# A change to a kernel

A Trainium2 kernel in Tile for eight cores. Each change is traced through the code before it is run; then its result is given, and at the end why.

## The inputs

From the reference program:

~~~python
kernel_name = 'mk_decoder_postln_d1_seqx_r8_cc8c5e'
~~~

The reference program's inputs, by name, type and shape, before any split over the cores:

~~~text
x: bfloat16 [32, 64, 256]
ctx_2048: bfloat16 [32, 64, 256]
L0_attn_w_project: bfloat16 [768, 256]
L0_attn_w_out: bfloat16 [256, 256]
L0_xattn_Wq: bfloat16 [64, 64]
L0_xattn_bq: bfloat16 [64]
L0_xattn_Wk: bfloat16 [64, 64]
L0_xattn_bk: bfloat16 [64]
L0_xattn_Wv: bfloat16 [64, 64]
L0_xattn_bv: bfloat16 [64]
L0_xattn_Wo: bfloat16 [64, 64]
L0_xattn_bo: bfloat16 [64]
L0_ffn_w1: bfloat16 [1024, 256]
L0_ffn_b1: bfloat16 [1024]
L0_ffn_ln_g: bfloat16 [1024]
L0_ffn_ln_b: bfloat16 [1024]
L0_ffn_w2: bfloat16 [256, 1024]
L0_ffn_b2: bfloat16 [256]
~~~

## The kernel

This version passes the check below.

~~~python
import math
import numpy as np
import ml_dtypes
import concourse.bass as bass
import concourse.tile as tile
from concourse import mybir
F32 = mybir.dt.float32
BF = mybir.dt.bfloat16
F16 = mybir.dt.float16
ACT = mybir.ActivationFunctionType
ALU = mybir.AluOpType
AX = mybir.AxisListType
EPS = 1e-5
MAGIC = 1536.0
WMAGIC = 192.0
SH = ("core_a", "core_b", "hbm")
def input_shard_spec():
    return {"x": (SH, None, None), "ctx_2048": (SH, None, None)}
def _consts():
    a = np.zeros((128, 192), np.float32)
    a[:, 0:128] = np.eye(128)
    k = np.arange(128) % 64
    a[:, 128:192] = np.where(k[:, None] > np.arange(64)[None, :], -1e9, 0.0)
    c = np.zeros((128, 512), np.float32)
    kc = 8
    inv = 1.0 / 10000.0 ** (np.arange(0, kc, 2, dtype=np.float32) / kc)
    f = np.arange(256, dtype=np.float32)[:, None] * inv[None, :].astype(np.float32)
    pos = np.concatenate([f, f], axis=-1)
    cos, sin = np.cos(pos).T, np.sin(pos).T
    c[:, 0:256] = np.tile(np.concatenate([cos, sin, cos, sin]), (4, 1))
    c[:, 256:512] = np.tile(np.concatenate([cos, cos, sin, sin]), (4, 1))
    R = np.zeros((8, 8), np.float32)
    for i in range(4):
        R[i, i + 4] = -1.0
        R[i + 4, i] = 1.0
    I8 = np.eye(8, dtype=np.float32)
    e = np.zeros((64, 640), np.float32)
    for h in range(8):
        for blk, (mq, mk) in enumerate([(I8, I8), (R, I8), (I8, R), (R, R)]):
            e[8 * h:8 * h + 8, 32 * h + 8 * blk:32 * h + 8 * blk + 8] = mq.T
            e[8 * h:8 * h + 8, 256 + 32 * h + 8 * blk:256 + 32 * h + 8 * blk + 8] = mk.T
    e[:, 512:576] = np.eye(64)
    e[:, 576:640] = np.eye(64)
    return [v.astype(ml_dtypes.bfloat16) for v in (a, c, e)]
def _constf():
    c = np.zeros((128, 4), np.float32)
    par = (np.arange(128) // 16) % 2
    c[:, 0] = par == 0
    c[:, 1] = par == 1
    c[:, 2] = -0.5
    return c
FLOOR = 1e-5 * math.sqrt(EPS)
def kernel(tc, ins, outs):
    nc = tc.nc
    out = outs[0][:, :, :]
    ins = {k: v[tuple(slice(None) for _ in v.shape)] for k, v in ins.items()}
    V, S, G, PE = nc.vector, nc.scalar, nc.gpsimd, nc.tensor
    ca, cc_, ce = _consts()
    ca_d = nc.inline_tensor(ca, name="kconst_a")
    cc_d = nc.inline_tensor(cc_, name="kconst_c")
    ce_d = nc.inline_tensor(ce, name="kconst_e")
    cf_d = nc.inline_tensor(_constf(), name="kconst_f")
    with tc.sbuf_pool(name="wp", bufs=1) as wp, \
         tc.sbuf_pool(name="work", bufs=2) as wk:
        def sb(name, shape, dt=BF):
            return wp.tile(shape, dt, name=name)
        ring = [0]
        def psS(dt=F32, n=1024, k=None):
            if k is None:
                k = ring[0] % 3
                ring[0] += 1
            return pools[0].tile([128, n], dt, name="psS%d" % k, tag="S%d" % k, bufs=1)
        def psm(shape, dt=F32, tag="M"):
            return pools[0].tile(shape, dt, name="ps" + tag, tag=tag, bufs=1)
        pools = [None]
        xs = sb("xs", [128, 2, 256])
        wpj = sb("wpj", [128, 6, 256])
        wou = sb("wou", [128, 2, 256])
        ca = sb("ca", [128, 192])
        ct = sb("ct", [128, 512])
        ce = sb("ce", [64, 640])
        cf = sb("cf", [128, 4], F32)
        cx = sb("cx", [128, 2, 256])
        wq = sb("wq", [64, 4, 64])
        bi = sb("bi", [64, 4])
        w1 = sb("w1", [128, 8, 256])
        w2 = sb("w2", [128, 2, 1024])
        b1z = sb("b1z", [128, 1024])
        lg = sb("lg", [128, 1024])
        lb = sb("lb", [128, 1024])
        b2 = sb("b2", [128, 256])
        SP = nc.sync
        wpv = ins["L0_attn_w_project"].rearrange("(c p) d -> p c d", p=128)
        SP.dma_start(out=ca[:], in_=ca_d[:, :])
        S.dma_start(out=wpj[:, 0:4], in_=wpv[:, 0:4])
        SP.dma_start(out=xs[:], in_=ins["x"].flatten_outer_dims().rearrange("(p q) d -> q p d", q=128))
        S.dma_start(out=wpj[:, 4:6], in_=wpv[:, 4:6])
        nc.scalar.preload_act_table_set("natural_log_exp_and_others")
        SP.dma_start(out=cf[:], in_=cf_d[:, :])
        SP.dma_start(out=ce[:], in_=ce_d[:, :])
        SP.dma_start(out=wou[:], in_=ins["L0_attn_w_out"].rearrange("(c p) d -> p c d", p=128))
        SP.dma_start(out=cx[:], in_=ins["ctx_2048"].flatten_outer_dims().rearrange("(p q) d -> q p d", q=128))
        SP.dma_start(out=ct[:], in_=cc_d[:, :])
        SP.dma_start(out=w1[:], in_=ins["L0_ffn_w1"].rearrange("(c p) d -> p c d", p=128))
        SP.dma_start(out=w2[:], in_=ins["L0_ffn_w2"].rearrange("(c p) d -> p c d", p=128))
        for i, n in ((1, "Wk"), (0, "Wq"), (2, "Wv"), (3, "Wo")):
            G.dma_start(out=wq[:, i, :], in_=ins["L0_xattn_" + n])
        with nc.allow_non_contiguous_dma(reason="bias columns"):
            for i, n in ((1, "bk"), (0, "bq"), (2, "bv"), (3, "bo")):
                G.dma_start(out=bi[:, i:i + 1], in_=ins["L0_xattn_" + n].unsqueeze(1))
        ident, maskn = ca[:, 0:128], ca[:, 128:192]
        trq, trk = ct[:, 0:256], ct[:, 256:512]
        eqk = [ce[:, 0:256], ce[:, 256:512]]
        dup64 = ce[:, 512:640]
        mh = cf[:, 2:3]
        vab = sb("vab", [128, 2, 2, 16, 17])
        wxT = sb("wxT", [128, 2, 2, 256])
        wbd = sb("wbd", [128, 2, 128])
        dz = [sb("dz%d" % p, [128, 128]) for p in range(2)]
        v9 = [sb("v9_%d" % p, [128, 2, 2, 8, 9]) for p in range(2)]
        onesf = sb("onesf", [128, 128], F32)
        wrm = sb("wrm", [128, 512])
        V.memset(wrm[:], 0.0)
        V.memset(vab[:], 0.0)
        for p in range(2):
            V.memset(vab[0:64, p, 0, :, 16:17], 1.0)
            V.memset(vab[64:128, p, 1, :, 16:17], 1.0)
        V.memset(wxT[:], 0.0)
        V.memset(wbd[:], 0.0)
        for p in range(2):
            G.memset(v9[p][:, :, :, :, 8:9], 1.0)
        G.memset(b1z[:].bitcast(F32), 0.0)
        G.memset(onesf[:], 1.0)
        for p in range(2):
            G.memset(dz[p][:], 0.0)
        SP.dma_start(out=b1z[0:1, :], in_=ins["L0_ffn_b1"].unsqueeze(0))
        SP.dma_start(out=lg[:], in_=ins["L0_ffn_ln_g"].partition_broadcast(128))
        SP.dma_start(out=lb[:], in_=ins["L0_ffn_ln_b"].partition_broadcast(128))
        SP.dma_start(out=b2[:], in_=ins["L0_ffn_b2"].partition_broadcast(128))
        xT = [sb("xT%d" % p, [128, 2, 128]) for p in range(2)]
        wpT = sb("wpT", [128, 2, 768])
        woT = sb("woT", [128, 2, 256])
        qT = [[sb("qT%d%d" % (p, e), [128, 2, 128]) for e in range(2)] for p in range(2)]
        kT = [sb("kT%d" % p, [128, 2, 128]) for p in range(2)]
        PT = [sb("PT%d" % p, [128, 4, 4, 64]) for p in range(2)]
        rc = sb("rc", [128, 96], F32)
        rcs = rc[:, 0:32].rearrange("p (a h o) -> p a h o", a=2, o=1)
        rcx = rc[:, 32:96].rearrange("p (a b t h o) -> p a b t h o", a=2, b=2, t=2, o=1)
        x1 = [sb("x1_%d" % p, [128, 256]) for p in range(2)]
        sts = {}
        def masks(p):
            sts[p] = [psm([128, 256], tag="B%d" % j) for j in range(4)]
            for j in range(4):
                PE.matmul(sts[p][j][:].rearrange("k (a q) -> k a q", a=4), ident,
                          maskn.unsqueeze(1).to_broadcast([128, 4, 64]), start=True, stop=False, skip_group_check=True)
        def trans4(dst, src):
            for dh in range(2):
                for c in range(2):
                    PE.transpose(dst[:, dh, c * 128:(c + 1) * 128], src[:, c, dh * 128:(dh + 1) * 128], ident)
        def x_trans(p, dst):
            for dh in range(2):
                PE.transpose(dst[:, dh, :], xs[:, p, dh * 128:(dh + 1) * 128], ident)
            V.tensor_copy(xT[p][:], dst)
        def proj(p, o_, b0):
            for c in range(2):
                for dh in range(2):
                    PE.matmul(o_[:, c, :], wpT[:, dh, b0 + c * 128:b0 + (c + 1) * 128], xT[p][:, dh, :], start=dh == 0, stop=dh == 1)
        def proj_v(p, o_):
            for dh in range(2):
                PE.matmul(o_, xT[p][:, dh, :], wpT[:, dh, 512:768], start=dh == 0, stop=dh == 1)
            cp = V.tensor_copy if p == 0 else S.copy
            cp(vab[0:64, p, 0, :, 0:16], o_[0:64].rearrange("q (h c) -> q h c", c=16))
            cp(vab[64:128, p, 1, :, 0:16], o_[64:128].rearrange("q (h c) -> q h c", c=16))
        def scores(p):
            for c in range(2):
                for par in range(2):
                    for bb in range(2):
                        for j in range(4):
                            o = (c * 2 + par) * 64
                            PE.matmul(sts[p][j][64 * bb:64 * bb + 64, o:o + 64],
                                      kT[p][32 * j:32 * j + 32, c, 64 * bb:64 * bb + 64],
                                      qT[p][par][32 * j:32 * j + 32, c, 64 * bb:64 * bb + 64],
                                      start=False, stop=True, skip_group_check=True)
            for j in range(4):
                S.activation(PT[p][:, j].rearrange("k a q -> k (a q)"), sts[p][j][:], ACT.Exp, scale=0.25)
        def layernorm(o, s, nm):
            st6 = wk.tile([128, 6], F32, name=nm + "_st")
            mv = wk.tile([128, 2], F32, name=nm + "_mv")
            ve = wk.tile([128, 1], F32, name=nm + "_ve")
            rs = wk.tile([128, 1], F32, name=nm + "_rs")
            V.bn_stats(st6[:], s)
            V.bn_aggr(mv[:], st6[:])
            V.tensor_scalar(ve[:], mv[:, 1:2], EPS, None, ALU.add)
            G.tensor_tensor(rs[:], ve[:], mh, ALU.pow)
            yield
            V.tensor_scalar(o, s, mv[:, 0:1], rs[:], ALU.subtract, ALU.mult)
            return mv, rs
        def self_tail(p, tags="MMM"):
            o = psm([128, 16, 17], tag=tags[0])
            for h in range(16):
                c, j, par = h // 8, (h % 8) // 2, h % 2
                for bb in range(2):
                    PE.matmul(o[64 * bb:64 * bb + 64, h], PT[p][:, j, c * 2 + par, :], vab[:, p, bb, h], start=True, stop=True)
            yield
            att = wk.tile([128, 16, 16], BF, name="att")
            V.reciprocal(rcs[:, p], o[:, :, 16:17])
            V.tensor_tensor(att[:], o[:, :, 0:16], rcs[:, p].to_broadcast([128, 16, 16]), ALU.mult)
            yield
            af = att[:].rearrange("q h c -> q (h c)")
            t = psm([128, 2, 128], BF, tag=tags[1])
            for dh in range(2):
                PE.transpose(t[:, dh, :], af[:, dh * 128:(dh + 1) * 128], ident)
            aT = wk.tile([128, 2, 128], BF, name="aT")
            V.tensor_copy(aT[:], t[:])
            yield
            t = psm([128, 256], tag=tags[2])
            for dh in range(2):
                PE.matmul(t[:], aT[:, dh, :], woT[:, dh, :], start=dh == 0, stop=dh == 1)
            s1 = wk.tile([128, 256], F32, name="s1")
            V.tensor_tensor(s1[:], t[:], xs[:, p, :], ALU.add)
            yield from layernorm(x1[p][:], s1[:], "ln1")
        bx = sb("bx", [128, 5], F32)
        bvd = sb("bvd", [128, 1])
        KS = [[sb("KS%d%d" % (p, g), [128, 2, 256]) for g in range(2)] for p in range(2)]
        QS = [[sb("QS%d%d" % (p, g), [128, 2, 256]) for g in range(2)] for p in range(2)]
        def cross_wx(i, t):
            for half in range(2):
                PE.matmul(t[64 * half:64 * half + 64, :], wq[:, i, :], eqk[i], start=True, stop=True)
            S.copy(wxT[0:64, i, 0, :], t[0:64, :])
            S.copy(wxT[64:128, i, 1, :], t[64:128, :])
        def cross_wbd(t):
            for i in range(2):
                for half in range(2):
                    PE.matmul(t[64 * half:64 * half + 64, i, :], wq[:, 2 + i, :], ident[0:64, 0:64], start=True, stop=True)
            S.copy(wbd[0:64, :, 0:64], t[0:64])
            S.copy(wbd[64:128, :, 64:128], t[64:128])
        def cross_bias(t):
            for i in range(2):
                for g in range(2):
                    PE.matmul(t[:, 2 * i + g:2 * i + g + 1], eqk[i][:, g * 128:(g + 1) * 128], bi[:, i:i + 1], start=True, stop=True)
            PE.matmul(t[:, 4:5], dup64, bi[:, 2:3], start=True, stop=True)
            S.copy(bx[:, 0:4], t[:, 0:4])
            S.copy(bvd[:], t[:, 4:5])
        def cross_bias_o(t):
            PE.matmul(t[:], wbd[:, 1, :], bvd[:], start=True, stop=False)
            PE.matmul(t[:], dup64, bi[:, 3:4], start=False, stop=True)
            V.tensor_copy(bx[:, 4:5], t[:])
        def rope_mm(t, i, g, src):
            for bb in range(2):
                PE.matmul(t[:, bb, :], wxT[:, i, bb, g * 128:(g + 1) * 128], src, start=True, stop=True)
        def ks_stt(p, g, t):
            V.scalar_tensor_tensor(KS[p][g][:], t, bx[:, 2 + g:3 + g], trk.unsqueeze(1).to_broadcast([128, 2, 256]), ALU.add, ALU.mult)
        def ks_evac(p, g, t):
            kb = wk.tile([128, 2, 256], BF, name="kb")
            S.activation(kb[:], t, ACT.Identity, bias=bx[:, 2 + g:3 + g])
            G.tensor_tensor(KS[p][g][:], kb[:], trk.unsqueeze(1).to_broadcast([128, 2, 256]), ALU.mult)
        def qs_evac(p, g, t, bbs=(0, 1)):
            for bb in bbs:
                V.scalar_tensor_tensor(QS[p][g][:, bb, :], t[:, bb, :], bx[:, g:g + 1], trq, ALU.add, ALU.mult)
        def v_mm(p, t):
            for sc in range(2):
                PE.matmul(t[:, sc].rearrange("p b c -> p (b c)"), cx[:, p, sc * 128:(sc + 1) * 128], wbd[:, 0, :], start=True, stop=True)
        def v_evac(p, t):
            V.tensor_copy(v9[p][:, :, :, :, 0:8].rearrange("s k b h c -> s (k b) h c"), t[:].rearrange("s k b (h c) -> s (k b) h c", c=8))
        isq = 1.0 / math.sqrt(8.0)
        on = [sb("on%d" % p, [128, 256]) for p in range(2)]
        ont = [sb("ont%d" % p, [128, 2, 2, 8, 8]) for p in range(2)]
        x2 = [sb("x2_%d" % p, [128, 256]) for p in range(2)]
        accs = {}
        sct, pts = {}, {}
        def unit(u):
            return u // 8, u // 4 % 2, 2 * (u % 2), u // 2 % 2
        def scores_x(u):
            p, bb, j0, g = unit(u)
            sct[u] = psS().rearrange("s (j c t) -> s j c t", j=2, c=2)
            for sc in range(2):
                for jj in range(2):
                    j = 32 * (j0 + jj)
                    PE.matmul(sct[u][:, jj, sc, :], KS[p][g][j:j + 32, bb, sc * 128:(sc + 1) * 128],
                              QS[p][g][j:j + 32, bb, :], start=True, stop=True)
        def exp_x(u):
            pts[u] = wk.tile([128, 2, 2, 256], BF, name="pt", bufs=6)
            S.activation(pts[u][:], sct[u][:], ACT.Exp, scale=isq)
        def pv_heads(p, bb, h, pt):
            for tb in range(2):
                for sc in range(2):
                    PE.matmul(accs[p, bb][:, tb, h, :], pt[:, sc, tb * 128:(tb + 1) * 128], v9[p][:, sc, bb, h, :], start=sc == 0, stop=sc == 1)
        def norm_x(p, bb):
            acc = accs[p, bb]
            V.reciprocal(rcx[:, p, bb], acc[:, :, :, 8:9])
            V.tensor_tensor(ont[p][:, :, bb], acc[:, :, :, 0:8], rcx[:, p, bb].to_broadcast([128, 2, 8, 8]), ALU.mult)
        def pv_x(u):
            p, bb, j0, g = unit(u)
            if u % 4 == 0:
                accs[p, bb] = psm([128, 2, 8, 9], tag="A")
            for jj in range(2):
                pv_heads(p, bb, 4 * g + j0 + jj, pts[u][:, jj])
            if u % 4 == 3:
                norm_x(p, bb)
        lnst = {}
        def cross_tail(p):
            t = psm([128, 256], BF)
            for tb in range(2):
                PE.transpose(t[:, tb * 128:(tb + 1) * 128], ont[p][:, tb].rearrange("t b h c -> t (b h c)"), ident)
            V.tensor_copy(on[p][:], t[:])
            yield
            t = psm([128, 256])
            PE.matmul(t[:], wbd[:, 1, :], on[p][:], start=True, stop=True)
            s2 = wk.tile([128, 256], F32, name="s2")
            V.scalar_tensor_tensor(s2[:], t[:], bx[:, 4:5], x1[p][:], ALU.add, ALU.add)
            lnst[p] = yield from layernorm(x2[p][:], s2[:], "ln2")
        onesb = sb("onesb", [128, 1])
        G.memset(onesb[:], 1.0)
        wa = [sb("wa%d" % i, [128, 2048]) for i in range(2)]
        mw = sb("mw", [128, 2], F32)
        iw = sb("iw", [128, 2], F32)
        w1T = sb("w1T", [128, 2, 1024])
        w2T = sb("w2T", [128, 8, 256])
        identh = sb("identh", [128, 128], F16)
        wfl = [w1[:].rearrange("p c d -> p (c d)"), w2[:].rearrange("p c d -> p (c d)")]
        wz = [sb("wz%d" % i, [128, 2048]) for i in range(2)]
        def w_abs(i, k):
            ks, U16 = slice(k * 1024, (k + 1) * 1024), mybir.dt.uint16
            V.tensor_scalar(wa[i][:, ks].bitcast(U16), wfl[i][:, ks].bitcast(U16), 0x7FFF, None, ALU.bitwise_and)
        def w_scale(i):
            t = psm([128, 1])
            for c in range(16):
                PE.matmul(t[:], wa[i][:, c * 128:(c + 1) * 128], onesb[:], start=c == 0, stop=c == 15)
            wt = wk.tile([128, 1], F32, name="wt")
            V.tensor_copy(wt[:], t[:])
            yield
            t = psm([128, 1])
            PE.matmul(t[:], onesf[:], wt[:], start=True, stop=True)
            V.tensor_scalar(mw[:, i:i + 1], t[:], 1.0 / 262144.0, 1e-5, ALU.mult, ALU.max)
            V.reciprocal(iw[:, i:i + 1], mw[:, i:i + 1])
            w_q1(i, 0)
            w_q1(i, 1)
        wcs = {}
        def w_q1(i, k):
            ks = slice(k * 1024, (k + 1) * 1024)
            wcs[i, k] = wk.tile([128, 1024], BF, name="wc", bufs=2)
            G.tensor_scalar(wcs[i, k][:], wfl[i][:, ks], iw[:, i:i + 1], WMAGIC, ALU.mult, ALU.add)
        def w_q2(i, k):
            ks = slice(k * 1024, (k + 1) * 1024)
            V.tensor_scalar(wz[i][:, ks], wcs[i, k][:], WMAGIC - 1.0, WMAGIC + 1.0, ALU.max, ALU.min)
        def w_trans(i, q, t):
            for c in range(8):
                if i == 0:
                    src = wz[0][:, c * 256 + q * 128:c * 256 + q * 128 + 128]
                else:
                    ic, dd = q * 4 + c // 2, c % 2
                    src = wz[1][:, dd * 1024 + ic * 128:dd * 1024 + ic * 128 + 128]
                PE.transpose(t[:, c * 128:(c + 1) * 128], src, ident)
        def w_evac(i, q, t):
            dst = w1T[:, q, :] if i == 0 else w2T[:, q * 4:(q + 1) * 4, :].rearrange("p c d -> p (c d)")
            V.tensor_scalar(dst, t, WMAGIC, None, ALU.subtract)
        def w1_trans(q):
            t = psm([128, 1024], BF)
            w_trans(0, q, t)
            w_evac(0, q, t[:])
        every = [sb("every0", [128, 8, 258]), sb("every1", [128, 8, 256])]
        mine = [sb("mine0", [128, 258]), sb("mine1", [128, 256])]
        def col(nm):
            return wk.tile([128, 1], F32, name=nm)
        hs = [slice(0, 512), slice(512, 1024)]
        fst = [{}, {}]
        def ffn_quant(p):
            F = fst[p]
            mv, rs = lnst[p]
            ms, rr, am, tq, qs, a, dq, hdq, idq = [col("f%d" % i) for i in range(9)]
            V.tensor_reduce(am[:], x2[p][:], AX.X, ALU.max, apply_absolute_value=True)
            V.tensor_scalar(tq[:], am[:], FLOOR, 1.0 / 127.0, ALU.max, ALU.mult)
            V.reciprocal(qs[:], tq[:])
            xq = wk.tile([128, 256], F16, name="xq")
            V.scalar_tensor_tensor(ms[:], rs[:], mv[:, 1:2], rs[:], ALU.mult, ALU.mult)
            V.tensor_scalar(xq[:], x2[p][:], qs[:], MAGIC, ALU.mult, ALU.add)
            V.tensor_scalar(ms[:], ms[:], EPS, None, ALU.add)
            G.tensor_tensor(rr[:], ms[:], mh, ALU.pow)
            yield
            t = psm([128, 2, 128], F16)
            for dh in range(2):
                PE.transpose(t[:, dh, :], xq[:, dh * 128:(dh + 1) * 128], identh[:])
            xqT = wk.tile([128, 2, 128], BF, name="xqT")
            V.tensor_scalar(xqT[:], t[:], MAGIC, 127.0, ALU.subtract, ALU.min)
            F["xqT"] = xqT
            yield
            V.tensor_scalar(a[:], am[:], rr[:], 1e-5, ALU.mult, ALU.max)
            V.tensor_scalar(dq[:], a[:], mw[:, 0:1], 1.0 / 127.0, ALU.mult, ALU.mult)
            V.reciprocal(idq[:], dq[:])
            V.tensor_scalar(hdq[:], dq[:], 0.5, None, ALU.mult)
            V.tensor_copy(dz[p][:, 0:1], idq[:])
            t = psm([128, 128], BF)
            PE.transpose(t[:], dz[p][:], ident)
            dzT = wk.tile([128, 128], BF, name="dzT")
            yield
            V.tensor_copy(dzT[:], t[:])
            F.update(dzT=dzT, hdq=hdq)
        def ffn_u(p):
            fst[p]["u"] = psS(k=1 + p)
        def warm_on(t, n):
            for _ in range(n):
                PE.matmul(t, wrm[:, 0:128], wrm[:, 0:t.shape[-1]], start=True, stop=True)
        def ffn_mm1a(p):
            F = fst[p]
            for h in hs:
                for dh in range(2):
                    PE.matmul(F["u"][:, h], F["xqT"][:, dh, :], w1T[:, dh, h], start=dh == 0, stop=False)
        def ffn_mm1b(p):
            F = fst[p]
            for h in hs:
                PE.matmul(F["u"][:, h], F["dzT"][:], b1z[:, h], start=False, stop=True)
        def ffn_act(p):
            F = fst[p]
            u, hdq = F["u"], F["hdq"]
            th = wk.tile([128, 1024], F32, name="th")
            sl = wk.tile([128, 1024], F32, name="sl")
            ge = wk.tile([128, 1024], BF, name="ge")
            st = wk.tile([128, 2, 6], F32, name="fst")
            for h in hs:
                S.activation(th[:, h], u[:, h], ACT.Tanh, scale=hdq[:])
            for h in hs:
                yield
                V.scalar_tensor_tensor(sl[:, h], th[:, h], 1.0, u[:, h], ALU.add, ALU.mult)
                S.activation(ge[:, h], sl[:, h], ACT.Gelu, scale=hdq[:])
            for i, h in enumerate(hs):
                yield
                V.bn_stats(st[:, i, :], ge[:, h])
            mv2 = wk.tile([128, 2], F32, name="fmv")
            V.bn_aggr(mv2[:], st[:].rearrange("p a b -> p (a b)"))
            ve, r2, ssq, am2, tq2, qs2, rr2, a2, dq2 = [col("g%d" % i) for i in range(9)]
            V.tensor_scalar(ve[:], mv2[:, 1:2], EPS, None, ALU.add)
            G.tensor_tensor(r2[:], ve[:], mh, ALU.pow)
            x2b = wk.tile([128, 256], BF, name="x2b")
            G.tensor_tensor(x2b[:], x2[p][:], b2[:], ALU.add)
            yield
            z = wk.tile([128, 1024], BF, name="z")
            y = wk.tile([128, 1024], BF, name="y")
            if p == 0:
                nb = col("nb")
                V.tensor_scalar(nb[:], mv2[:, 0:1], r2[:], -1.0, ALU.mult, ALU.mult)
                S.activation(z[:], ge[:], ACT.Identity, scale=r2[:], bias=nb[:])
                yield
                V.tensor_tensor(z[:], z[:], lg[:], ALU.mult)
                V.tensor_tensor(y[:], z[:], lb[:], ALU.add)
            else:
                V.scalar_tensor_tensor(z[:], ge[:], mv2[:, 0:1], lg[:], ALU.subtract, ALU.mult)
                yield
                V.scalar_tensor_tensor(y[:], z[:], r2[:], lb[:], ALU.mult, ALU.add)
            sq = wk.tile([128, 1024], BF, name="sq")
            S.activation(sq[:], y[:], ACT.Square, accum_out=ssq[:])
            yield
            V.tensor_reduce(am2[:], y[:], AX.X, ALU.max, apply_absolute_value=True)
            V.tensor_scalar(tq2[:], am2[:], FLOOR, 1.0 / 127.0, ALU.max, ALU.mult)
            V.reciprocal(qs2[:], tq2[:])
            yq = wk.tile([128, 1024], F16, name="yq")
            yqT = wk.tile([128, 1024], BF, name="yqT")
            o = psm([128, 256], tag="A")
            warm_on(o[:], 10 * p)
            ts = [psS(F16, 512, k=0), psm([128, 512], F16)]
            for i, h in enumerate(hs):
                V.tensor_scalar(yq[:, h], y[:, h], qs2[:], MAGIC, ALU.mult, ALU.add)
                for c in range(4):
                    cc = slice(i * 512 + c * 128, i * 512 + (c + 1) * 128)
                    PE.transpose(ts[i][:, c * 128:(c + 1) * 128], yq[:, cc], identh[:])
            V.tensor_scalar(ssq[:], ssq[:], 1.0 / 1024.0, EPS, ALU.mult, ALU.add)
            G.tensor_tensor(rr2[:], ssq[:], mh, ALU.pow)
            yield
            for i, h in enumerate(hs):
                V.tensor_scalar(yqT[:, h], ts[i][:], MAGIC, 127.0, ALU.subtract, ALU.min)
                for c in range(4 * i, 4 * i + 4):
                    PE.matmul(o[:], yqT[:, c * 128:(c + 1) * 128], w2T[:, c, :], start=c == 0, stop=c == 7)
            V.tensor_scalar(a2[:], am2[:], rr2[:], 1e-5, ALU.mult, ALU.max)
            V.tensor_scalar(dq2[:], a2[:], mw[:, 1:2], 1.0 / 127.0, ALU.mult, ALU.mult)
            yield
            s3 = wk.tile([128, 256], F32, name="s3")
            V.scalar_tensor_tensor(s3[:], o[:], dq2[:], x2b[:], ALU.mult, ALU.add)
            yield from layernorm(mine[p][:, 0:256], s3[:], "ln3")
        def exchange(p):
            with tc.collective(replica_groups=[list(range(8))], shared_outs=[every[p][:]], sems=1) as cc:
                (recv,) = cc.sems
                inc = cc.remote_dma_broadcast_einops(every[p][:], mine[p][:], remote_sem=recv, repeat="R p f -> S p R f")
                cc.wait_inc(recv, inc, acquire=[every[p][:]])
            nc.sync.dma_start(out=out.flatten_outer_dims().rearrange("(r p q) d -> p q r d", r=8, p=2)[p], in_=every[p][:, :, 0:256])
        cnt = sb("cnt", [128, 2], F32)
        okc = sb("okc", [128, 2], F32)
        unsafe = sb("unsafe", [128, 1], mybir.dt.int32)
        def check_ranges():
            cj = wk.tile([128, 96], BF, name="cj")
            V.tensor_scalar(cj[:], rc[:], 1e25, 0.0, ALU.is_le, ALU.add, accum_out=cnt[:, 0:1])
            V.tensor_scalar(cj[:], rc[:], 1e-25, 0.0, ALU.is_ge, ALU.add, accum_out=cnt[:, 1:2])
            V.tensor_reduce(okc[:, 0:1], cnt[:], AX.X, ALU.add)
            V.tensor_scalar(mine[0][:, 256:258], okc[:, 0:1].to_broadcast([128, 2]), 191.5, None, ALU.is_ge)
        def gather_flag():
            V.tensor_reduce(okc[:, 1:2], every[0][:, :, 256], AX.X, ALU.add)
            t = psm([128, 1], tag="S2")
            PE.matmul(t[:], onesf[:], okc[:, 1:2], start=True, stop=True)
            V.tensor_scalar(unsafe[:], t[:], 1023.5, None, ALU.is_lt)
        def recompute():
            nm = sb("nm", [128, 4, 32])
            V.memset(nm[:], 0.0)
            def sel(j, i, n):
                return ident[32 * j:32 * j + 32, 32 * j + i:32 * j + i + 1].to_broadcast([32, n])
            def neg_max_T():
                t = psm([128, 128], BF, "M")
                PE.transpose(t[:], nm[:].rearrange("p j i -> p (j i)"), ident)
                nmT = wk.tile([128, 128], BF, name="nmT")
                V.tensor_copy(nmT[:], t[:])
                return nmT
            for p in range(2):
                for j in range(4):
                    t = psm([128, 4, 64], tag="S%d" % (j % 3))
                    for a_ in range(4):
                        for bb in range(2):
                            o = t[64 * bb:64 * bb + 64, a_, :]
                            PE.matmul(o, maskn, ident[:, 0:64], start=True, stop=False, skip_group_check=True)
                            PE.matmul(o, qT[p][a_ % 2][32 * j:32 * j + 32, a_ // 2, 64 * bb:64 * bb + 64],
                                      kT[p][32 * j:32 * j + 32, a_ // 2, 64 * bb:64 * bb + 64], start=False, stop=True, skip_group_check=True)
                    V.tensor_reduce(nm[:, j, 0:4], t[:], AX.X, ALU.max, negate=True)
                nmT = neg_max_T()
                for j in range(4):
                    t = psm([128, 256], tag="S%d" % (j % 3))
                    PE.matmul(t[:].rearrange("k (a q) -> k a q", a=4), ident,
                              maskn.unsqueeze(1).to_broadcast([128, 4, 64]), start=True, stop=False, skip_group_check=True)
                    for a_ in range(4):
                        for bb in range(2):
                            o = t[64 * bb:64 * bb + 64, 64 * a_:64 * a_ + 64]
                            PE.matmul(o, kT[p][32 * j:32 * j + 32, a_ // 2, 64 * bb:64 * bb + 64],
                                      qT[p][a_ % 2][32 * j:32 * j + 32, a_ // 2, 64 * bb:64 * bb + 64], start=False, stop=False, skip_group_check=True)
                            PE.matmul(o, sel(j, a_, 64), nmT[32 * j:32 * j + 32, 64 * bb:64 * bb + 64], start=False, stop=True, skip_group_check=True)
                    S.activation(PT[p][:, j].rearrange("k a q -> k (a q)"), t[:], ACT.Exp, scale=0.25)
                run(self_tail(p))
                for g in range(2):
                    qa = psm([128, 2, 256])
                    rope_mm(qa, 0, g, x1[p][:])
                    qs_evac(p, g, qa)
                for bb in range(2):
                    for h in range(8):
                        g, j = h // 4, h % 4
                        t = psm([128, 2, 256], tag="S%d" % (h % 3))
                        for c in range(2):
                            PE.matmul(t[:, c, :], QS[p][g][32 * j:32 * j + 32, bb, c * 128:(c + 1) * 128], KS[p][g][32 * j:32 * j + 32, bb, :],
                                      start=True, stop=True)
                        V.tensor_reduce(nm[:, j, 2 * g:2 * g + 2], t[:], AX.X, ALU.max, negate=True)
                    nmT = neg_max_T()
                    accs[p, bb] = psm([128, 2, 8, 9], tag="A")
                    for h in range(8):
                        g, j = h // 4, h % 4
                        t = psm([128, 2, 256], tag="S%d" % (h % 3))
                        for sc in range(2):
                            PE.matmul(t[:, sc, :], KS[p][g][32 * j:32 * j + 32, bb, sc * 128:(sc + 1) * 128],
                                      QS[p][g][32 * j:32 * j + 32, bb, :], start=True, stop=False, skip_group_check=True)
                            for c in range(2):
                                PE.matmul(t[:, sc, c * 128:(c + 1) * 128], sel(j, 2 * g + c, 128), nmT[32 * j:32 * j + 32, :], start=False, stop=True, skip_group_check=True)
                        pt = wk.tile([128, 2, 256], BF, name="ptf")
                        S.activation(pt[:], t[:], ACT.Exp, scale=isq)
                        pv_heads(p, bb, h, pt)
                    norm_x(p, bb)
                run(cross_tail(p))
                run(ffn_quant(p))
                ffn_u(p)
                ffn_mm1a(p)
                ffn_mm1b(p)
                run(ffn_act(p))
            for p in range(2):
                exchange(p)
        def run(gen, n=99):
            for _ in range(n):
                if next(gen, "end") == "end":
                    return
        E = mybir.EngineType
        def warm(n, cols=512, tag="B0"):
            wt_ = psm([128, 512], tag=tag)
            for _ in range(n):
                PE.matmul(wt_[:, 0:cols], wrm[:, 0:128], wrm[:, 0:cols], start=True, stop=True)
        with tc.manual_schedule(engines={E.PE, E.Activation, E.DVE, E.Pool}):
          with tc.psum_pool(name="ps1", bufs=1) as ps1:
            pools[0] = ps1
            T2 = [128, 2, 256]
            warm(5)
            masks(0)
            mt = psm([128, 2, 128], BF, "B4")
            x_trans(0, mt[:])
            tq_ = psm(T2, BF, "B5")
            trans4(tq_, wpj[:, 0:2])
            S.copy(wpT[:, :, 0:256], tq_[:])
            tk_ = psm(T2, BF, "B6")
            trans4(tk_, wpj[:, 2:4])
            V.tensor_copy(wpT[:, :, 256:512], tk_[:])
            q0 = psm([128, 2, 128], tag="B4")
            proj(0, q0, 0)
            S.activation(qT[0][0][:], q0[:], ACT.Copy, scale=cf[:, 0:1])
            tv_ = psm(T2, BF, "B7")
            trans4(tv_, wpj[:, 4:6])
            k0 = psm([128, 2, 128], tag="B5")
            proj(0, k0, 256)
            V.tensor_copy(kT[0][:], k0[:])
            V.tensor_scalar(qT[0][1][:], q0[:], cf[:, 1:2], None, ALU.mult)
            S.copy(wpT[:, :, 512:768], tv_[:])
            xt1 = psm([128, 2, 128], BF, "B6")
            x_trans(1, xt1[:])
            scores(0)
            v0 = psm([128, 256], tag="B7")
            proj_v(0, v0[:])
            q1 = psm([128, 2, 128], tag="B4")
            proj(1, q1, 0)
            k1 = psm([128, 2, 128], tag="B5")
            proj(1, k1, 256)
            V.tensor_scalar(qT[1][1][:], q1[:], cf[:, 1:2], None, ALU.mult)
            to_ = psm(T2, BF, "B6")
            trans4(to_, wou)
            st0 = self_tail(0, ("B7", "B4", "B5"))
            run(st0, 1)
            S.activation(qT[1][0][:], q1[:], ACT.Copy, scale=cf[:, 0:1])
            S.copy(woT[:], to_)
            run(st0, 1)
            V.tensor_copy(kT[1][:], k1[:])
            wx = psm([128, 256], tag="B0")
            cross_wx(1, wx[:])
            wx = psm([128, 256], tag="B1")
            cross_wx(0, wx[:])
            bt = psm([128, 2, 64], tag="B2")
            cross_wbd(bt)
            run(st0, 1)
            cbt = psm([128, 5], tag="B3")
            cross_bias(cbt)
            ks0 = psm(T2, tag="B6")
            rope_mm(ks0, 1, 0, cx[:, 0, :])
            run(st0, 1)
            ks_stt(0, 0, ks0[:])
            ks1 = psm(T2, tag="B7")
            rope_mm(ks1, 1, 1, cx[:, 0, :])
            ks_evac(0, 1, ks1[:])
            masks(1)
            vp0 = psm([128, 2, 2, 64], tag="B4")
            v_mm(0, vp0)
            scores(1)
            ks2 = psm(T2, tag="B5")
            rope_mm(ks2, 1, 0, cx[:, 1, :])
            ks_evac(1, 0, ks2[:])
            ks3 = psm(T2, tag="B7")
            rope_mm(ks3, 1, 1, cx[:, 1, :])
            v1t = psm([128, 256], tag="B0")
            proj_v(1, v1t[:])
            ks_evac(1, 1, ks3[:])
            run(st0)
            v_evac(0, vp0)
            qa = psm(T2, tag="B6")
            rope_mm(qa, 0, 0, x1[0][:])
            qb = psm(T2, tag="B5")
            rope_mm(qb, 0, 1, x1[0][:])
            for bb in range(2):
                qs_evac(0, 0, qa, (bb,))
                qs_evac(0, 1, qb, (bb,))
          with tc.psum_pool(name="ps2", bufs=1, reuse_waits="tile") as ps2:
            pools[0] = ps2
            ring[0] = 0
            st1, ct0, fq0 = self_tail(1), cross_tail(0), ffn_quant(0)
            def rope_q(g):
                t = psm(T2)
                rope_mm(t, 0, g, x1[1][:])
                qs_evac(1, g, t)
            def v_pair1():
                t = psm([128, 2, 2, 64], tag="A")
                v_mm(1, t)
                v_evac(1, t)
            ws0, ws1 = w_scale(0), w_scale(1)
            plan = {
                0: [v_pair1, lambda: run(st1, 1), lambda: w_abs(0, 0)],
                1: [lambda: run(st1, 1), lambda: w_abs(0, 1)],
                2: [lambda: run(st1), lambda: V.tensor_copy(identh[:], ident)],
                3: [lambda: run(ws0, 1)],
                4: [lambda: run(ws0, 1)],
                5: [lambda: rope_q(0)],
                6: [lambda: rope_q(1), lambda: w_abs(1, 0)],
                7: [lambda: cross_bias_o(psm([128, 1])), lambda: w_abs(1, 1)],
                8: [lambda: run(ws1, 1), lambda: w_q2(0, 0)],
                9: [lambda: run(ws1, 1), lambda: w_q2(0, 1)],
                10: [lambda: run(ct0, 1)],
                11: [lambda: run(ct0, 1)],
                12: [lambda: run(ct0), lambda: run(fq0, 1), lambda: w1_trans(0)],
                13: [lambda: w1_trans(1), lambda: w_q2(1, 0)],
                14: [lambda: run(fq0, 2), lambda: w_q2(1, 1)],
                15: [lambda: run(fq0)],
            }
            scores_x(0)
            scores_x(1)
            run(st1, 2)
            for u in range(16):
                if u < 14:
                    scores_x(u + 2)
                exp_x(u)
                if u >= 2:
                    pv_x(u - 2)
                for f in plan.get(u, ()):
                    f()
            nc.scalar.preload_act_table_set("gelu_and_others")
            ffn_u(0)
            ffn_mm1a(0)
            pv_x(14)
            pv_x(15)
            ffn_mm1b(0)
            fa0 = ffn_act(0)
            fa1 = ffn_act(1)
            ct1 = cross_tail(1)
            run(ct1, 2)
            run(fa0, 1)
            run(ct1)
            w2p = psS(BF, 2048, k=0)
            w_trans(1, 0, w2p[:, 0:1024])
            w_trans(1, 1, w2p[:, 1024:2048])
            ffn_u(1)
            warm_on(fst[1]["u"][:, 0:512], 4)
            fq1 = ffn_quant(1)
            run(fq1, 1)
            run(fa0, 1)
            run(fq1, 1)
            w_evac(1, 0, w2p[:, 0:1024])
            ffn_mm1a(1)
            run(fa0, 1)
            run(fq1, 1)
            w_evac(1, 1, w2p[:, 1024:2048])
            run(fq1)
            ffn_mm1b(1)
            run(fa1, 1)
            check_ranges()
            run(fa0, 2)
            run(fa1, 2)
            run(fa0, 1)
            run(fa1, 1)
            run(fa0, 1)
            run(fa1, 1)
            run(fa0, 1)
            run(fa0, 1)
            run(fa1, 1)
            run(fa0, 1)
            run(fa1, 1)
            run(fa0)
            exchange(0)
            run(fa1)
            gather_flag()
            exchange(1)
        rv = nc.values_load(unsafe[0:1, 0:1], min_val=0, max_val=1)
        with tc.If(rv > 0):
            with tc.psum_pool(name="ps3", bufs=1) as ps3:
                pools[0] = ps3
                recompute()
~~~

## The check

Each version is built for the chip and then run in the instruction-level simulator with its race detector on. The run must end, and the outputs must be finite and agree with the reference within bounds. A version can fail by a data race, a semaphore race, a deadlock, NaN or inf, wrong values, a read of memory that it has not written, or a refusal by the build. The simulator fills memory that was never written with NaN and refuses most reads of bytes that still belong to an earlier tile. Tile gives a tile its slot at its first write; tiles of one tag take their slots in the order in which the code first writes them, while other ready work may be reordered; a deadlock over slots is found when the kernel is built.

## Change 1, to the kernel above

~~~diff
--- before.py
+++ after.py
@@ -319,26 +319,25 @@
         identh = sb("identh", [128, 128], F16)
         wfl = [w1[:].rearrange("p c d -> p (c d)"), w2[:].rearrange("p c d -> p (c d)")]
         wz = [sb("wz%d" % i, [128, 2048]) for i in range(2)]
-        def w_abs(i, k):
+        def w_abs(i, k, eng):
             ks, U16 = slice(k * 1024, (k + 1) * 1024), mybir.dt.uint16
-            V.tensor_scalar(wa[i][:, ks].bitcast(U16), wfl[i][:, ks].bitcast(U16), 0x7FFF, None, ALU.bitwise_and)
-        def w_scale(i):
-            t = psm([128, 1])
-            for c in range(16):
-                PE.matmul(t[:], wa[i][:, c * 128:(c + 1) * 128], onesb[:], start=c == 0, stop=c == 15)
-            wt = wk.tile([128, 1], F32, name="wt")
+            eng.tensor_scalar(wa[i][:, ks].bitcast(U16), wfl[i][:, ks].bitcast(U16), 0x7FFF, None, ALU.bitwise_and)
+        def w_scales():
+            t = psm([128, 2])
+            for i in range(2):
+                for c in range(16):
+                    PE.matmul(t[:, i:i + 1], wa[i][:, c * 128:(c + 1) * 128], onesb[:], start=c == 0, stop=c == 15)
+            wt = wk.tile([128, 2], F32, name="wt")
             V.tensor_copy(wt[:], t[:])
             yield
-            t = psm([128, 1])
+            t = psm([128, 2])
             PE.matmul(t[:], onesf[:], wt[:], start=True, stop=True)
-            V.tensor_scalar(mw[:, i:i + 1], t[:], 1.0 / 262144.0, 1e-5, ALU.mult, ALU.max)
-            V.reciprocal(iw[:, i:i + 1], mw[:, i:i + 1])
-            w_q1(i, 0)
-            w_q1(i, 1)
+            V.tensor_scalar(mw[:], t[:], 1.0 / 262144.0, 1e-5, ALU.mult, ALU.max)
+            V.reciprocal(iw[:], mw[:])
         wcs = {}
         def w_q1(i, k):
             ks = slice(k * 1024, (k + 1) * 1024)
-            wcs[i, k] = wk.tile([128, 1024], BF, name="wc", bufs=2)
+            wcs[i, k] = wk.tile([128, 1024], BF, name="wc", bufs=4)
             G.tensor_scalar(wcs[i, k][:], wfl[i][:, ks], iw[:, i:i + 1], WMAGIC, ALU.mult, ALU.add)
         def w_q2(i, k):
             ks = slice(k * 1024, (k + 1) * 1024)
@@ -621,6 +620,8 @@
             bt = psm([128, 2, 64], tag="B2")
             cross_wbd(bt)
             run(st0, 1)
+            w_abs(0, 0, V)
+            w_abs(0, 1, V)
             cbt = psm([128, 5], tag="B3")
             cross_bias(cbt)
             ks0 = psm(T2, tag="B6")
@@ -663,24 +664,25 @@
                 t = psm([128, 2, 2, 64], tag="A")
                 v_mm(1, t)
                 v_evac(1, t)
-            ws0, ws1 = w_scale(0), w_scale(1)
+            wss = w_scales()
+            early = {
+                5: [lambda: rope_q(0)],
+            }
             plan = {
-                0: [v_pair1, lambda: run(st1, 1), lambda: w_abs(0, 0)],
-                1: [lambda: run(st1, 1), lambda: w_abs(0, 1)],
-                2: [lambda: run(st1), lambda: V.tensor_copy(identh[:], ident)],
-                3: [lambda: run(ws0, 1)],
-                4: [lambda: run(ws0, 1)],
-                5: [lambda: rope_q(0)],
-                6: [lambda: rope_q(1), lambda: w_abs(1, 0)],
-                7: [lambda: cross_bias_o(psm([128, 1])), lambda: w_abs(1, 1)],
-                8: [lambda: run(ws1, 1), lambda: w_q2(0, 0)],
-                9: [lambda: run(ws1, 1), lambda: w_q2(0, 1)],
-                10: [lambda: run(ct0, 1)],
-                11: [lambda: run(ct0, 1)],
-                12: [lambda: run(ct0), lambda: run(fq0, 1), lambda: w1_trans(0)],
-                13: [lambda: w1_trans(1), lambda: w_q2(1, 0)],
-                14: [lambda: run(fq0, 2), lambda: w_q2(1, 1)],
-                15: [lambda: run(fq0)],
+                0: [v_pair1, lambda: run(st1, 1), lambda: w_abs(1, 0, V)],
+                1: [lambda: run(st1, 1), lambda: w_abs(1, 1, V)],
+                2: [lambda: run(wss, 1)],
+                3: [lambda: run(st1), lambda: run(wss), lambda: V.tensor_copy(identh[:], ident),
+                    lambda: [w_q1(i, k) for i in range(2) for k in range(2)]],
+                6: [lambda: rope_q(1)],
+                7: [lambda: w_q2(0, 0), lambda: cross_bias_o(psm([128, 1]))],
+                8: [lambda: w_q2(0, 1), lambda: w1_trans(0)],
+                9: [lambda: w1_trans(1)],
+                10: [lambda: w_q2(1, 0)],
+                11: [lambda: run(ct0, 1), lambda: w_q2(1, 1)],
+                12: [lambda: run(ct0, 1)],
+                13: [lambda: run(ct0)],
+                14: [lambda: run(fq0, 1)],
             }
             scores_x(0)
             scores_x(1)
@@ -689,20 +691,26 @@
                 if u < 14:
                     scores_x(u + 2)
                 exp_x(u)
+                for f in early.get(u, ()):
+                    f()
                 if u >= 2:
                     pv_x(u - 2)
                 for f in plan.get(u, ()):
                     f()
             nc.scalar.preload_act_table_set("gelu_and_others")
+            run(fq0, 1)
+            pv_x(14)
+            pv_x(15)
             ffn_u(0)
             ffn_mm1a(0)
-            pv_x(14)
-            pv_x(15)
-            ffn_mm1b(0)
             fa0 = ffn_act(0)
             fa1 = ffn_act(1)
             ct1 = cross_tail(1)
-            run(ct1, 2)
+            run(ct1, 1)
+            run(fq0, 1)
+            run(ct1, 1)
+            run(fq0)
+            ffn_mm1b(0)
             run(fa0, 1)
             run(ct1)
             w2p = psS(BF, 2048, k=0)
~~~

### Trace

1. The diff, hunk by hunk.
 - `w_abs` gains an engine argument. `w_scale(i)` becomes `w_scales()`: one `psm([128, 2])` (tag M) holds both sums, `wt` becomes [128, 2], and `mw`/`iw` are written whole. The `w_q1` calls leave it.
 - `wc` goes from `bufs=2` to `bufs=4`.
 - `w_abs(0, 0, V)` and `w_abs(0, 1, V)` move into the ps1 phase, after `run(st0, 1)`.
 - The plan is redrawn: an `early` dict runs `rope_q(0)` at 5; wss, w_q1, w_q2, w1_trans, ct0 and fq0 get new trips. Trip 15 has nothing.
 - After the loop come fq0's second step, pv_x(14), pv_x(15), `ffn_u(0)`, `ffn_mm1a(0)`, then ct1 and fq0 interleaved, then `ffn_mm1b(0)`. These touch tags M, A and S1.

2. `w_scales` in PSUM. Column 0 takes 16 matmuls with `start=c == 0`; column 1 then does the same. Does the second start destroy column 0? The Trainium skill's PSUM page says a first matmul clears written bits over the bank, not data, and that only a later accumulation of the other group would suffer. Group 0 has its 16th matmul issued before group 1 begins, and the PE completes matmuls in program order. Column 0 keeps its data. The second matmul gives [128, 2] from `onesf` (F32) and `wt` (F32), and `mw[:]`, [128, 2], matches. Values are unchanged.

3. The moved `w_abs`. `w1` is loaded by `SP.dma_start(out=w1[:], ...)` before the schedule, so Tile's dependency covers the read in ps1. `wa[0]` is fully written by k = 0 and 1 before trip 2's matmuls; `wa[1]` is written in plans 0 and 1. The engine is still V on SBUF uint16, a legal operand. `onesb` is set by `G.memset` earlier. Nothing is read unwritten.

4. `wc` with 4 buffers. Four `w_q1` calls in trip 3 write (0,0), (0,1), (1,0), (1,1), each to its own slot. The four `w_q2` reads are at trips 7, 8, 10 and 11. With four slots no write needs an earlier release. Growth is 2 × 2048 bytes per partition. The large items (about 75 KiB in `wp`, under 100 KiB in `wk`) leave it well clear of 208 KiB.

5. Weight order. `iw` is written by `run(wss)` in trip 3, before the w_q1 list there. `w1_trans(0)` at trip 8 reads columns from both halves of `wz[0]`; `w_q2(0, 0)` at 7 and `w_q2(0, 1)` earlier in trip 8 write both. `wz[1]` is complete at 11 and `w_trans(1, ...)` comes after the loop. `identh` is written at 3 and first used in fq0's second step.

6. QS[1] and x1[1]. Unit 8 gives p=1, g=0 and is scored at u=6; `rope_q(0)` runs in `early` at u=5. Unit 10 gives g=1, scored at u=8; `rope_q(1)` runs at plan 6. `x1[1]` ends at plan 3 with `run(st1)`. The order holds.

7. ct0. Unit 7 is `pv_x` at u=9, which calls `norm_x(0, 1)`; ct0 starts at 11, so `ont[0]` is filled. `bx[:, 4:5]` is written at 7, before ct0's second step at 12. `lnst[0]` is set at 13 and fq0 begins at 14. M tiles in trips 2 to 13 are each written and read within one step, except st1's `o`: that is written in its first step and read in its second, and `run(st1, 2)` before the loop runs these back to back.

8. fq0's steps, counted by yield. Step 1 ends after `G.tensor_tensor(rr[:], ...)`: trip 14. Step 2 transposes into an M tile, evacuates to `xqT`, sets `F["xqT"]`: the call just after the preload. So `ffn_mm1a(0)` finds both xqT and w1T. Step 3 does the scalars, then `t = psm([128, 128], BF)`, `PE.transpose(t[:], dz[p][:], ident)`, and yields with t not yet read. Step 4 is `V.tensor_copy(dzT[:], t[:])`. Step 3 is the second new call, `run(fq0, 1)` after `run(ct1, 1)`; step 4 is `run(fq0)` after the next `run(ct1, 1)`.

9. Does anything claim tag M between steps 3 and 4? The code between them is ct1's second step: `t = psm([128, 256])`, `PE.matmul(t[:], wbd[:, 1, :], on[p][:], start=True, stop=True)`, `V.scalar_tensor_tensor(s2[:], t[:], ...)`, then layernorm up to its yield. `psm` defaults to `tag="M"` with `bufs=1`, so both tiles want the single M slot. The earlier kernel ran step 3 at trip 14 and step 4 at trip 15, with only `w_q2`, exp and `pv_x(13)` (tag A) between, so no other M tile came in there.

10. Following the slot. Call fq0's tile T1 and ct1's tile T2. T1 gets the slot at the transpose. T2 gets it at its matmul, which needs T1 released; T1's release depends on all its accessors, including the `dzT` copy. Could the copy be issued first? The section is under `tc.manual_schedule(engines={E.PE, E.Activation, E.DVE, E.Pool})`, so DVE keeps written order: the `s2` instruction, bn_stats, bn_aggr, the `ve` add, and only then the `dzT` copy. The `s2` instruction reads T2, so it waits for the matmul; the matmul waits for T1's release; that waits for the `dzT` copy; the copy stands behind `s2` on DVE. The circle closes. `reuse_waits="tile"` names how reuse waits are formed; it does not put the copy ahead of `s2`.

11. Is there another slot or an alias? `pools[0]` is ps2 at both calls, the tag is the same, and the shape only sets the slot size. `sct` and `fst` use S tags and `accs` uses A, so none of them offers a second M.

12. The remaining places. `ffn_u(0)` takes tag S1: unit 14 used that ring slot, and its exp at trip 14 precedes. `ffn_mm1b(0)` follows step 4, so `dzT` is named in F. fa0's own M tile `ts[1]` is written and read in two adjacent `run(fa0, 1)` calls, as printed. No further fault appears.

13. Forecast. The arithmetic and the data order hold in steps 2 to 7. The circle of steps 9 and 10 does not depend on timing: it follows from the written order on DVE and the one M buffer, so it should surface when slots are assigned at build, before any value is computed.

Verdict before the run: it deadlocks (chance of passing: 4 in 100).

### Result

The version deadlocked.

~~~text
concourse.bass_interp.DeadlockException: Deadlock detected!
Tile psM_957 (needed by I-958, InstMatmult from kernel.py::308) is waiting for a slot of tag 'M' of pool 'ps2' (bufs=1); all of that tag's slots are held by psM_954.
If the tiles on a line above must be live at the same time, raise bufs= for their tag or give some of them another tag.
Core 0, ins I-960, InstTensorScalarPtr from kernel.py::310 deadlocked waiting for instruction I-958, InstMatmult from kernel.py::308 to complete in instruction I-960
Core 0, ins I-965, InstBNStats from kernel.py::191 deadlocked waiting for instruction I-960, InstTensorScalarPtr from kernel.py::310 to complete in instruction I-965
Core 0, ins I-966, InstBNStatsAggregate from kernel.py::192 deadlocked waiting for instruction I-965, InstBNStats from kernel.py::191 to complete in instruction I-966
Core 0, ins I-967, InstTensorScalarPtr from kernel.py::193 deadlocked waiting for instruction I-966, InstBNStatsAggregate from kernel.py::192 to complete in instruction I-967
Core 0, ins I-968, InstTensorTensor from kernel.py::194 deadlocked waiting for instruction I-967, InstTensorScalarPtr from kernel.py::193 to complete in instruction I-968
Core 0, ins I-969, InstTensorCopy from kernel.py::395 deadlocked waiting for instruction I-967, InstTensorScalarPtr from kernel.py::193 to start in instruction I-969
Core 0, ins I-970, InstMatmult from kernel.py::410 deadlocked waiting for instruction I-969, InstTensorCopy from kernel.py::395 to complete in instruction I-970
Core 0, ins I-970, InstMatmult from kernel.py::410 deadlocked waiting for instruction I-958, InstMatmult from kernel.py::308 to start in instruction I-970
Core 0, ins I-971, InstMatmult from kernel.py::410 deadlocked waiting for instruction I-969, InstTensorCopy from kernel.py::395 to complete in instruction I-971
Core 0, ins I-971, InstMatmult from kernel.py::410 deadlocked 
~~~

## Trying a fix

Steps 9 and 10 found this fault. psM_954 is fq0's dz transpose tile, psM_957 the one ct1's matmul I-958 wants. I-960 is the `s2` instruction, and I-969, the `dzT` copy, waits through I-967 behind it. Running `run(fq0)` before ct1's second step frees M.

~~~diff
--- before.py
+++ after.py
@@ -709,6 +709,6 @@
             run(ct1, 1)
             run(fq0, 1)
+            run(fq0)
             run(ct1, 1)
-            run(fq0)
             ffn_mm1b(0)
             run(fa0, 1)
~~~

The `dzT` copy now precedes `s2` on DVE and needs only the transpose, so M is released before I-958's tile asks for it. ct1's first step still precedes and reads its own M tile. `ffn_mm1b(0)` still follows the filling of `dzT`. No tile or byte is added and both generators take the same number of steps. The remaining risk is a second fault that the build's stop hid, such as the moved weight work or `wc` space; the recount finds none. Chance of passing: 92 in 100.

The patched version passed the check.

The run confirms that freeing M before ct1's matmul ends the cycle, and that the swap uncovers no second fault in the check; the patched version was not run on a chip. It cures the fault. It gives up only the placing of ct1's second step between fq0's last two. Moving the `yield` of `ffn_quant` from before to after the `dzT` copy would also mend it, untried.

## Why change 1 failed

The rule is the code's own: `psm` gives tag M `bufs=1`, a slot is free only after its tile's last reader, and `manual_schedule` holds DVE to the written order. Before the change, trips 14 and 15 held `ffn_quant`'s last two steps, and no other M tile was written between them.

On a chip. The build stops while the instructions are being ordered, so no program exists and nothing reaches a chip.

The trace in hindsight. Steps 9 and 10 decided it, and step 8's count of four steps in `ffn_quant` agrees with the code.

The result bears out step 10 on `reuse_waits="tile"`: it did not free the slot. The patched version supports steps 2 to 7 only in the simulator; it keeps those lines.

To carry over. When interleaving generator steps under a fixed engine order, check for each tag whether a yield leaves tiles with a pending reader in all of its slots, and whether a step run in between writes another tile of that tag. It deadlocks if the pending reader that would free the slot must itself wait for that write, through data or through the fixed order of any engine; here the reader of the new tile stood ahead of the pending one on DVE.
